# A change to a kernel

A Trainium2 kernel in raw Bass. Each change is traced through the code before it is run; then its result is given, and at the end why.

## The inputs

From the reference program:

~~~python
kernel_name = 'mk_conv_preact_d1_conv_nchw512_a931c7'
_drawn_inputs = setup_inputs
def setup_inputs(seed: int = 0):
    np.random.seed(seed)
    _w = jnp.asarray
    def _rec_inputs():
        import jax
        import jax.numpy as jnp
        _gk = jax.random.key(seed)
        x = -7.109e-05 + 0.9999 * jax.random.normal(jax.random.fold_in(_gk, 1), (8, 512, 128, 128), jnp.float32)
        return x
    x = _rec_inputs()
    def _L0_conv_setup():
        import jax, jax.numpy as jnp
        import numpy as np
        GROUPS = 32
        C = 512
        CG = C // GROUPS
        B, H, W = (8, 128, 128)
        EPS = 1e-05
        def _gn(x, w, b):
            m = jnp.mean(x, axis=(2, 3), keepdims=True)
            v = jnp.mean((x - m) ** 2, axis=(2, 3), keepdims=True)
            xn = (x - m) * jax.lax.rsqrt(v + EPS)
            return xn * w[None, :, None, None] + b[None, :, None, None]
        def _conv1x1(x, w, b):
            return jnp.einsum('nchw,oc->nohw', x, w) + b[None, :, None, None]
        key = jax.random.key(seed)
        ks = jax.random.split(key, 12)
        s = lambda k, shape: jax.random.normal(k, shape, dtype=jnp.float32) * 0.05
        return {'x': jax.random.normal(ks[0], (B, C, H, W), dtype=jnp.float32), 'w_cc': s(ks[1], (CG, 2 * CG)), 'b_cc': s(ks[2], (CG,)), 'gn1_w': jnp.ones((CG,), jnp.float32), 'gn1_b': jnp.zeros((CG,), jnp.float32), 'w_s1': s(ks[3], (CG, CG)), 'b_s1': s(ks[4], (CG,)), 'w_ph': s(ks[5], (CG, CG)), 'b_ph': s(ks[6], (CG,)), 'w_pw': s(ks[7], (CG, CG)), 'b_pw': s(ks[8], (CG,)), 'w_s3': s(ks[9], (CG, CG, 3, 3)), 'b_s3': s(ks[10], (CG,)), 'gn2_w': jnp.ones((CG,), jnp.float32), 'gn2_b': jnp.zeros((CG,), jnp.float32)}
    _L0_conv_all = _L0_conv_setup()
    _L0_conv_in = {k: v for k, v in _L0_conv_all.items() if k in ('w_cc', 'b_cc', 'gn1_w', 'gn1_b', 'w_s1', 'b_s1', 'w_ph', 'b_ph', 'w_pw', 'b_pw', 'w_s3', 'b_s3', 'gn2_w', 'gn2_b', )}
    del _L0_conv_all
    return {
        "x": x,
        "L0_conv_w_cc": _L0_conv_in["w_cc"],
        "L0_conv_b_cc": _L0_conv_in["b_cc"],
        "L0_conv_gn1_w": _L0_conv_in["gn1_w"],
        "L0_conv_gn1_b": _L0_conv_in["gn1_b"],
        "L0_conv_w_s1": _L0_conv_in["w_s1"],
        "L0_conv_b_s1": _L0_conv_in["b_s1"],
        "L0_conv_w_ph": _L0_conv_in["w_ph"],
        "L0_conv_b_ph": _L0_conv_in["b_ph"],
        "L0_conv_w_pw": _L0_conv_in["w_pw"],
        "L0_conv_b_pw": _L0_conv_in["b_pw"],
        "L0_conv_w_s3": _L0_conv_in["w_s3"],
        "L0_conv_b_s3": _L0_conv_in["b_s3"],
        "L0_conv_gn2_w": _L0_conv_in["gn2_w"],
        "L0_conv_gn2_b": _L0_conv_in["gn2_b"],
    }
def setup_inputs(seed=0):
    import zlib
    import numpy as np
    out = dict(_drawn_inputs(seed))
    spreads = {'L0_conv_gn1_w': (1.0, 0.2),
     'L0_conv_gn1_b': (0.0, 0.8),
     'L0_conv_gn2_w': (1.0, 0.6),
     'L0_conv_gn2_b': (0.0, 0.8)}
    factors = {'L0_conv_w_s1': 22.983,
     'L0_conv_b_s1': 8.0,
     'L0_conv_w_ph': 8.0,
     'L0_conv_b_ph': 8.0,
     'L0_conv_w_pw': 8.0,
     'L0_conv_b_pw': 8.0,
     'L0_conv_b_s3': 64.0}
    for name, (base, spread) in spreads.items():
        noise = np.random.default_rng([zlib.crc32(name.encode()), seed]).standard_normal(out[name].shape)
        drawn = base * np.exp(spread * noise) if base else spread * noise
        out[name] = jnp.asarray(drawn.astype(out[name].dtype))
    for name, factor in factors.items():
        out[name] = (out[name] * factor).astype(out[name].dtype)
    return out
~~~

## The kernel

This version passes the check below. Parts that the changes do not touch are left out, as marked.

~~~python
from contextlib import ExitStack
import concourse.bass as bass
from concourse import mybir
F32 = mybir.dt.float32
BF16 = mybir.dt.bfloat16
ALU = mybir.AluOpType
ACT = mybir.ActivationFunctionType
AX_X = mybir.AxisListType.X
P = 128
N, C, HT, W = 8, 512, 128, 128
CG = 16
RB = P // CG
NB = HT // RB
GROUPS = N * C // CG
PIX = HT * W
WP = W + 2
UNITS = GROUPS // 2
XS = 4
EPS = 1e-5
KW = 3
HALO = 2 * CG * KW
HALF = 2
BB = 4
RUN = (NB - 2) * WP + W
W_LOADS = 6
PER = 4
def conv_attention(nc, x, by_channel, wconv, same_channel, row_masks, halo_mask, out):
    x_g = x.rearrange("n (g c) (b r) w -> (n g) r c b w", c=CG, r=RB)
    out_g = out.rearrange("n (g c) (b r) w -> (n g) r c b w", c=CG, r=RB)
    with ExitStack() as ctx:
        def sb(name, shape, dt=F32):
            return ctx.enter_context(nc.sbuf_tensor(name, shape, dt))
        def psum(name, shape):
            return ctx.enter_context(nc.psum_tensor(name, shape, F32))
        def sem(name):
            return ctx.enter_context(nc.semaphore(name))
        xt = sb("xt", [P, XS, 2, NB, W])
        gated = sb("gated", [P, 2, 2, NB, WP])
        halo = sb("halo", [HALO, 2, 2, NB * WP])
        sp_buf = sb("sp_buf", [P, 4, NB, W])
        junk = sb("junk", [P, 3, NB * W], BF16)
        weights = sb("weights", [P, by_channel.shape[1]])
        whalo_in = sb("whalo_in", [HALO, CG])
        masks = sb("masks", [P, 3, RB])
        hmask = sb("hmask", [HALO, RB])
        mask_pix = sb("mask_pix", [P, RB])
        W_conv = sb("W_conv", [P, KW, P])
        w_part = sb("w_part", [P, 2, KW, P])
        W_halo = sb("W_halo", [HALO, P])
        W_s1h = sb("W_s1h", [P, P])
        W_s1w = sb("W_s1w", [P, P])
        W_rows = sb("W_rows", [P, P])
# ... lines 53 to 59 left out
        M_chan = sb("M_chan", [P, P])
        S_chan = sb("S_chan", [P, P])
        sums = sb("sums", [P, 2, 2, NB])
# ... lines 63 to 73 left out
        negm = sb("negm", [P, 4, 2])
# ... lines 75 to 81 left out
        cgate = sb("cgate", [P, 2, 2])
        kfac = sb("kfac", [P, 4, 2])
        consts = sb("consts", [P, 8])
        ssum2 = sb("ssum2", [P, 4, 2])
        share2 = sb("share2", [P, 4, 2])
        negm2 = sb("negm2", [P, 4])
        ssq2 = sb("ssq2", [P, 4])
        var2_e = sb("var2_e", [P, 4])
        rstd2 = sb("rstd2", [P, 4])
        scale2 = sb("scale2", [P, 4])
        bias2 = sb("bias2", [P, 4])
        conv_ps = psum("conv_ps", [P, 2, HALF * BB, W])
        norm_ps = psum("norm_ps", [P, 512])
        pos_ps = psum("pos_ps", [P, 512])
        gn2_ps = psum("gn2_ps", [P, 512])
        cw_ps = psum("cw_ps", [P, 512])
        w_in = sem("w_in")
        w_dve = sem("w_dve")
        w_pe = sem("w_pe")
        w_pool = sem("w_pool")
        x_in = [[sem(f"x_in{s}{j}") for j in range(2)] for s in range(XS)]
        halo_in = [[sem(f"halo_in{s}{j}") for j in range(2)] for s in range(2)]
        stored = [sem(f"stored{s}") for s in range(4)]
        sums_done = sem("sums_done")
        tot_done = sem("tot_done")
# ... lines 107 to 120 left out
        mod_done = sem("mod_done")
        conv_mm = sem("conv_mm")
        evac = sem("evac")
        mean2_mm = sem("mean2_mm")
        maxima_mm = sem("maxima_mm")
        negm2_done = sem("negm2_done")
        sq2_done = sem("sq2_done")
# ... lines 128 to 138 left out
        cgn = sem("cgn")
        cgate_done = sem("cgate_done")
        kfac_done = sem("kfac_done")
        def later(n, first):
            return not isinstance(n, int) or n >= first
        def real(u):
            return not isinstance(u, int) or 0 <= u < UNITS
        def turns(eng, body):
            first, last = 1, (UNITS - 4) // PER
            for t in range(-3, first * PER):
                body(t, t % PER)
            with eng.Fori(first, last) as turn:
                for q in range(PER):
                    body(turn * PER + q, q)
            for t in range(last * PER, UNITS + 1):
                body(t, t % PER)
# ... lines 155 to 160 left out
        wconv_rep = wconv_rep.rearrange("p (kw kh o) -> p kw kh o", kw=KW, kh=3)
        V = {n: vec[:, i:i + 1] for i, n in enumerate(_VECS)}
        MAXIMA = slice(2, 2 + 2 * RB)
        VAR2 = slice(2, 3)
        block = ctx.enter_context(nc.Block())
        @block.sync
        def _(sp):
            sp.dma_start(weights[:].rearrange("p k -> p () k"), by_channel.rearrange("c k -> c () k").to_broadcast(
                [CG, RB, by_channel.shape[1]])).then_inc(w_in, 16)
            hv = wconv.rearrange("c (kw kh o) -> (c kw) kh o", kw=KW, kh=3)
            sp.dma_start(whalo_in[0:HALO // 2, :], hv[:, 0, :]).then_inc(w_in, 16)
            sp.dma_start(whalo_in[HALO // 2:HALO, :], hv[:, 2, :]).then_inc(w_in, 16)
            sp.dma_start(S_chan[:, :], same_channel).then_inc(w_in, 16)
            sp.dma_start(masks[:], row_masks).then_inc(w_in, 16)
            sp.dma_start(hmask[:, :], halo_mask).then_inc(w_in, 16)
            def body(t, q):
                u, s = t - 1, (q - 1) % XS
                v, vs = t + 3, (q + 3) % XS
                h, hs = t + 1, (q + 1) % 2
                def group(rows, n):
                    size = CG * PIX
                    at = n * size if isinstance(n, int) else sp.snap(n * size)
                    first = rows[0, 0]
                    return [bass.AP(tensor=first.tensor, offset=at + r * W, ap=[list(d) for d in first.ap])
                            for r in range(RB)]
                def load(j):
                    if real(v):
                        come = group(x_g, 2 * v + j)
                        if later(v, XS):
                            sp.wait_ge(final, 2 * (v - XS) + j + 1)
                        for r in range(RB):
                            sp.dma_start(xt[r:P:RB, vs, j], come[r]).then_inc(x_in[vs][j], 16)
                def store(j):
                    if real(u):
                        g = 2 * (s % 2) + j
                        to = group(out_g, 2 * u + j)
                        sp.wait_ge(final, 2 * u + j + 1)
                        for r in range(RB):
                            sp.dma_start(to[r], sp_buf[r:P:RB, g]).then_inc(stored[g], 16)
                def halo_rows(j):
                    if real(h):
                        flat = gated[:, hs, j].rearrange("p b w -> p (b w)")
                        sp.wait_ge(mod_done, 2 * h + j + 1)
                        for side in range(2):
                            row = RB - 1 if side == 0 else 0
                            src = flat[row:P:RB, 0:NB * WP]
                            at = 0 if side == 0 else WP
                            shifts = bass.AP(tensor=src.tensor, offset=src.offset + at,
                                             ap=[list(src.ap[0]), [1, KW], [1, RUN]])
                            to = WP if side == 0 else 0
                            sp.dma_start(halo[side * CG * KW:(side + 1) * CG * KW, hs, j, to:to + RUN],
                                         shifts).then_inc(halo_in[hs][j], 16)
                load(0)
                store(0)
                halo_rows(0)
                halo_rows(1)
                load(1)
                store(1)
            turns(sp, body)
            for g in range(4):
                sp.wait_ge(stored[g], 16 * RB * (GROUPS // 4))
        @block.gpsimd
        def _(pool):
            nc.gpsimd.memset(M_all[:, :], 1.0 / (CG * PIX)).then_inc(w_pool, 1)
            for i, value in enumerate((-0.5, 1.0 / (NB * W), 1.0, EPS)):
                nc.gpsimd.memset(consts[:, 2 * i:2 * i + 2], value).then_inc(w_pool, 1)
            nc.gpsimd.memset(halo[:], 0.0).then_inc(w_pool, 1)
            pool.wait_ge(w_pool, 6)
            pool.wait_ge(w_in, 16 * W_LOADS)
            def rstd2_power(u, s, j):
                g = 2 * (s % 2) + j
# ... lines 232 to 269 left out
            def gate_products(u, s, j):
                d = s % 2
                if j == 0:
                    pool.wait_ge(ghr_done, u + 1)
                    pool.wait_ge(gates_done, 4 * u + 4)
                    if later(u, 2):
                        pool.wait_ge(conv_mm, 4 * (u - 2) + 4)
                nc.gpsimd.tensor_tensor(gated[:, d, j, :, 1:1 + W],
                                        gate_w[:, d, j].unsqueeze(1).to_broadcast([P, NB, W]),
                                        gate_hr[:, d, j].unsqueeze(2).to_broadcast([P, NB, W]),
                                        ALU.mult).then_inc(gp_done, 1)
# ... lines 281 to 307 left out
        @block.scalar
        def _(act):
            act.wait_ge(w_in, 16 * W_LOADS)
            act.wait_ge(w_pool, 6)
            def evacuate(u, s, h):
                j, k = h // 2, h % 2
                g = 2 * (s % 2) + j
                act.wait_ge(conv_mm, 4 * u + h + 1)
                if k == 0:
                    if later(u, 2):
                        act.wait_ge(stored[g], 8 * RB * (u - s % 2))
                nc.scalar.activation(sp_buf[:, g, k * 8:k * 8 + 8], conv_ps[:, h % 2], ACT.Identity,
                                     bias=V["b_s3"], accum_out=ssum2[:, g, k:k + 1]).then_inc(evac, 1)
            def square2(u, s, j):
                g = 2 * (s % 2) + j
                n = 2 * u + j
                if j == 0:
                    act.wait_ge(mean2_mm, 2 * u + 1)
                else:
                    act.wait_ge(mean2_mm, 2 * u + 2)
                if later(n, 4):
                    act.wait_ge(sig2, n - 3)
                nc.scalar.activation(share2[:, g], gn2_ps[:, 0:2], ACT.Copy, scale=-1.0,
                                     accum_out=negm2[:, g:g + 1]).then_inc(negm2_done, 1)
                act.wait_ge(negm2_done, n + 1)
                act.wait_ge(evac, 2 * n + 2)
                if later(n, 1):
                    act.wait_ge(sq2_done, n)
                nc.scalar.activation(junk[:, 2], sp_buf[:, g].rearrange("p b w -> p (b w)"), ACT.Square,
                                     bias=negm2[:, g:g + 1], accum_out=ssq2[:, g:g + 1]).then_inc(sq2_done, 1)
            def variance2(u, s, j):
                g = 2 * (s % 2) + j
                n = 2 * u + j
                act.wait_ge(var2_mm, n + 1)
                if later(n, 4):
                    act.wait_ge(rstd2_done, n - 3)
                nc.scalar.activation(var2_e[:, g:g + 1], gn2_ps[:, VAR2], ACT.Identity,
                                     bias=consts[:, 6:7]).then_inc(var2_done, 1)
            def spatial_gate(u, s, j):
                g = 2 * (s % 2) + j
                n = 2 * u + j
                act.wait_ge(rstd2_done, n + 1)
                if later(n, 4):
                    act.wait_ge(sig2, n - 3)
                nc.scalar.activation(scale2[:, g:g + 1], rstd2[:, g:g + 1], ACT.Copy,
                                     scale=V["gn2_w"]).then_inc(aff2, 1)
                act.wait_ge(aff2, 2 * n + 1)
                nc.scalar.activation(bias2[:, g:g + 1], negm2[:, g:g + 1], ACT.Identity,
                                     scale=scale2[:, g:g + 1], bias=V["gn2_b"]).then_inc(aff2, 1)
                act.wait_ge(aff2, 2 * n + 2)
                act.wait_ge(sq2_done, n + 1)
                flat = sp_buf[:, g].rearrange("p b w -> p (b w)")
                nc.scalar.activation(flat, flat, ACT.Sigmoid, scale=scale2[:, g:g + 1],
                                     bias=bias2[:, g:g + 1]).then_inc(sig2, 1)
            def body(t, q):
                a, sa = t + 1, (q + 1) % XS
                da = sa % 2
                b, sb_ = t - 1, (q - 1) % XS
                if real(b):
                    evacuate(b, sb_, 3)
                if real(a):
                    act.wait_ge(mean_mm, a + 1)
                    if later(a, 4):
# ... lines 371 to 377 left out
                        nc.scalar.activation(junk[:, j], xt[:, sa, j].rearrange("p b w -> p (b w)"), ACT.Square,
                                             bias=negm[:, sa, j:j + 1],
                                             accum_out=ssq[:, da, j:j + 1]).then_inc(sq_done, 1)
                if real(b):
                    square2(b, sb_, 1)
                if real(t):
                    evacuate(t, q, 0)
                if real(a):
                    pos = pos_ps[:, 0:2 * (NB + W)].rearrange("p (j n) -> p j n", j=2)
                    act.wait_ge(pos_mm, a + 1)
# ... lines 388 to 393 left out
                    for j in range(2):
                        nc.scalar.activation(gate_w[:, da, j], pos[:, j, NB:NB + W], ACT.Sigmoid,
                                             scale=rstd[:, sa, j:j + 1], bias=b_pos[:, 1:2]).then_inc(gates_done, 1)
                if real(b):
                    variance2(b, sb_, 1)
                if real(t):
                    evacuate(t, q, 1)
                if real(b):
                    spatial_gate(b, sb_, 1)
                if real(t):
                    square2(t, q, 0)
                if real(t):
                    evacuate(t, q, 2)
                    variance2(t, q, 0)
                    spatial_gate(t, q, 0)
                if real(a):
                    act.wait_ge(cgn, 9 * a + 9)
                    if later(a, 2):
                        act.wait_ge(kfac_done, a - 1)
# ... lines 413 to 415 left out
        def _(dve):
            made = [0]
            def link(ins):
                made[0] += 1
                ins.then_inc(w_dve, 1)
                dve.wait_ge(w_dve, made[0])
            dve.wait_ge(w_in, 16 * W_LOADS)
            def expand(dst, rep, mask, parts=P):
                link(nc.vector.tensor_tensor(dst.rearrange("p (o r) -> p o r", r=RB),
                                             rep.unsqueeze(2).to_broadcast([parts, CG, RB]),
                                             mask.unsqueeze(1).to_broadcast([parts, CG, RB]), ALU.mult))
            for kw in range(KW):
                expand(W_conv[:, kw], wconv_rep[:, kw, 1], masks[:, 1])
                for i, kh in enumerate((0, 2)):
                    expand(w_part[:, i, kw], wconv_rep[:, kw, kh], masks[:, kh])
                    link(nc.vector.tensor_tensor(W_conv[:, kw], W_conv[:, kw], w_part[:, i, kw], ALU.add))
            expand(W_halo[:, :], whalo_in[:, :], hmask[:, :], HALO)
            expand(W_s1h[:, :], ws1_rep[:, :], masks[:, 1])
            expand(W_ph[:, :], wph_rep[:, :], masks[:, 1])
            expand(W_pw[:, :], wpw_rep[:, :], masks[:, 1])
            expand(W_gmp[:, :], wcc_rep[:, 1], masks[:, 1])
            for dst, rep in ((W_s1w, ws1_rep[:, :]), (W_gap, wcc_rep[:, 0])):
                link(nc.vector.tensor_scalar(dst[:, :].rearrange("p (o r) -> p o r", r=RB),
                                             rep.unsqueeze(2).to_broadcast([P, CG, RB]), 1.0 / RB, None, ALU.mult))
            link(nc.vector.tensor_scalar(M_chan[:, :], S_chan[:, :], 1.0 / PIX, None, ALU.mult))
            link(nc.vector.tensor_scalar(mask_pix[:, :], masks[:, 1], float(PIX), None, ALU.mult))
            dve.wait_ge(w_pe, 1)
            link(nc.vector.tensor_copy(W_rows_m[:, :], pos_ps[:, 0:P]))
            link(nc.vector.tensor_copy(W_cols_m[:, :], pos_ps[:, P:2 * P]))
            link(nc.vector.tensor_scalar(W_rows[:, :], pos_ps[:, 0:P], 1.0 / W, None, ALU.mult))
            link(nc.vector.tensor_scalar(W_cols[:, :], pos_ps[:, P:2 * P], 1.0 / NB, None, ALU.mult))
            link(nc.vector.tensor_tensor(b_pos[:, :], pos_ps[:, 2 * P:2 * P + 2], vec[:, 4:6], ALU.add))
            for s in range(2):
                for col in (0, WP - 1):
                    link(nc.vector.memset(gated[:, s, :, :, col:col + 1], 0.0))
            def finish(u, s, j):
                g = 2 * (s % 2) + j
                n = 2 * u + j
# ... lines 454 to 460 left out
            def body(t, q):
# ... lines 462 to 487 left out
                def modulate(j):
                    if real(a):
                        dve.wait_ge(gp_done, 2 * a + j + 1)
                        nc.vector.scalar_tensor_tensor(gated[:, da, j, :, 1:1 + W], xt[:, sa, j],
                                                       negm[:, sa, j:j + 1], gated[:, da, j, :, 1:1 + W],
                                                       ALU.add, ALU.mult).then_inc(mod_done, 1)
                row_sums(0)
                if real(a):
# ... lines 496 to 540 left out
            turns(dve, body)
        @block.tensor
        def _(pe):
            pe.wait_ge(w_dve, 24)
            nc.tensor.matmul(pos_ps[:, 0:P], W_s1h[:, :], W_ph[:, :], start=True, stop=True)
            nc.tensor.matmul(pos_ps[:, P:2 * P], W_s1w[:, :], W_pw[:, :], start=True, stop=True)
            nc.tensor.matmul(pos_ps[:, 2 * P:2 * P + 1], W_ph[:, :], V["b_s1"], start=True, stop=True)
            nc.tensor.matmul(pos_ps[:, 2 * P + 1:2 * P + 2], W_pw[:, :], V["b_s1"], start=True,
                             stop=True).then_inc(w_pe, 1)
            pe.wait_ge(w_dve, 29)
            pe.wait_ge(w_pool, 6)
            pos = pos_ps[:, 0:2 * (NB + W)].rearrange("p (j n) -> p j n", j=2)
            def mm(ps, lhsT, rhs, start=True, stop=True):
                return nc.tensor.matmul(ps, lhsT, rhs, start=start, stop=stop)
            def body(t, q):
# ... lines 556 to 558 left out
                def mean():
                    if real(a):
                        pe.wait_ge(tot_done, a + 1)
                        if later(a, 1):
                            pe.wait_ge(var_done, a)
                        mm(norm_ps[:, 0:2], M_all[:, :], tot[:, da]).then_inc(mean_mm, 1)
                def maxima():
                    if real(a):
                        pe.wait_ge(mxx_done, a + 1)
                        if later(a, 1):
                            pe.wait_ge(ch_done, a)
                        mm(cw_ps[:, MAXIMA], M_chan[:, :], maxima_in[:, da]).then_inc(maxima_mm, 1)
                def mean2(u, s, j):
                    if real(u):
                        n = 2 * u + j
                        pe.wait_ge(evac, 2 * n + 2)
                        if later(n, 1):
                            pe.wait_ge(var2_done, n)
                        mm(gn2_ps[:, 0:2], M_chan[:, :], ssum2[:, 2 * (s % 2) + j]).then_inc(mean2_mm, 1)
                def var2(u, s, j):
                    if real(u):
                        g = 2 * (s % 2) + j
                        n = 2 * u + j
                        pe.wait_ge(sq2_done, n + 1)
                        pe.wait_ge(negm2_done, n + 1)
                        mm(gn2_ps[:, VAR2], M_chan[:, :], ssq2[:, g:g + 1]).then_inc(var2_mm, 1)
                def variance():
                    if real(a):
                        pe.wait_ge(sq_done, 2 * a + 2)
                        pe.wait_ge(negm_done, a + 1)
                        mm(norm_ps[:, 2:4], M_all[:, :], ssq[:, da]).then_inc(var_mm, 1)
                def positions():
                    if real(a):
                        pe.wait_ge(sums_done, 2 * a + 2)
                        pe.wait_ge(fold4_done, 2 * a + 2)
                        pe.wait_ge(negm_done, a + 1)
                        if later(a, 1):
                            pe.wait_ge(gates_done, 4 * a)
                        shift = negm[:, sa].unsqueeze(2)
                        mm(pos[:, :, 0:NB], W_rows[:, :], sums[:, da], stop=False)
                        mm(pos[:, :, 0:NB], W_rows_m[:, :], shift.to_broadcast([P, 2, NB]), start=False)
                        for i in range(4):
                            mm(pos[:, :, NB:NB + W], W_cols[:, :], fold4[:, da, :, i], start=i == 0, stop=False)
                        mm(pos[:, :, NB:NB + W], W_cols_m[:, :], shift.to_broadcast([P, 2, W]),
                           start=False).then_inc(pos_mm, 1)
                def channel():
                    if real(a):
                        pe.wait_ge(cin, 3 * a + 3)
                        pe.wait_ge(gmx_done, a + 1)
                        mm(cw_ps[:, 0:2], W_gap[:, :], gap_n[:, da], stop=False)
                        mm(cw_ps[:, 0:2], W_gmp[:, :], gmx_n[:, da], start=False).then_inc(ch_mm, 1)
                def conv(h, first, last):
                    if not real(t):
                        return
                    j, k = h // 2, h % 2
                    d = q % 2
                    if first == 0:
                        pe.wait_ge(mod_done, 2 * t + j + 1)
                        if later(4 * t + h, 2):
                            pe.wait_ge(evac, 4 * t + h - 1)
                    for i in range(first, last):
                        w, bank = i // 2, i % 2
                        band = (2 * k + bank) * BB
                        o = conv_ps[:, h % 2, bank * BB:(bank + 1) * BB]
                        if w < KW:
                            mm(o, W_conv[:, w], gated[:, d, j, band:band + BB, w:w + W],
                               start=w == 0, stop=False)
                        else:
                            if bank == 0:
                                pe.wait_ge(halo_in[d][j], 16 * (t - d) + 32)
                            rows = halo[:, d, j].rearrange("p (b w) -> p b w", w=WP)
                            ins = mm(o, W_halo[:, :], rows[:, band:band + BB, 0:W], start=False)
                    if last == 8:
                        ins.then_inc(conv_mm, 1)
                mean()
                conv(0, 0, 2)
                maxima()
                conv(0, 2, 4)
                mean2(b, sb_, 1)
                conv(0, 4, 7)
                variance()
                conv(0, 7, 8)
                positions()
                conv(1, 0, 1)
                var2(b, sb_, 1)
                conv(1, 1, 7)
                channel()
                conv(1, 7, 8)
                conv(2, 0, 3)
                mean2(t, q, 0)
                conv(2, 3, 8)
                conv(3, 0, 4)
                var2(t, q, 0)
                conv(3, 4, 8)
            turns(pe, body)
_VECS = ["b_cc", "gn1_w", "gn1_b", "b_s1", "b_ph", "b_pw", "b_s3", "gn2_w", "gn2_b"]
def kernel(**inputs):
    import numpy as np
    import concourse.bacc as bacc
    from concourse.bass_utils import run_bass_kernel_spmd
    def get(name):
        return np.asarray(inputs["L0_conv_" + name])
    r = np.arange(P) % RB
    o = np.arange(RB)
    same_channel = (np.arange(P)[:, None] // RB == np.arange(P)[None, :] // RB).astype(np.float32)
    row_masks = np.stack([o[None, :] == (r[:, None] + 1 - kh) for kh in range(3)], 1).astype(np.float32)
    halo_mask = np.zeros((HALO, RB), np.float32)
    halo_mask[:HALO // 2, 0] = 1
    halo_mask[HALO // 2:, RB - 1] = 1
    wconv = get("w_s3").transpose(1, 3, 2, 0).reshape(CG, KW * 3 * CG)
    arrays = {
        "x": np.asarray(inputs["x"]),
        "by_channel": np.concatenate([get("w_cc").reshape(CG, 2, CG).transpose(2, 1, 0).reshape(CG, 2 * CG),
                                      wconv, get("w_s1"), get("w_ph").T, get("w_pw").T,
                                      np.stack([get(n) for n in _VECS], 1)], 1),
        "wconv": wconv,
        "same_channel": same_channel,
        "row_masks": row_masks.reshape(P, 3 * RB),
        "halo_mask": halo_mask,
    }
    arrays = {f"in_{n}": np.ascontiguousarray(a) for n, a in arrays.items()}
    nc = bacc.Bacc("TRN2", target_bir_lowering=False, num_devices=1)
    t = {n[3:]: nc.dram_tensor(n, a.shape, mybir.dt.from_np(a.dtype), kind="ExternalInput").ap()
         for n, a in arrays.items()}
    out = nc.dram_tensor("out_0", (N, C, HT, W), F32, kind="ExternalOutput").ap()
    conv_attention(nc, t["x"], t["by_channel"], t["wconv"],
                   t["same_channel"], t["row_masks"], t["halo_mask"], out)
    res = run_bass_kernel_spmd(nc, [arrays], core_ids=[0])
    return res.results[0]["out_0"]
~~~

## The check

Each version is built for the chip and then run in the instruction-level simulator with its race detector on. The run must end, and the outputs must be finite and agree with the reference within bounds. A version can fail by a data race, a semaphore race, a deadlock, NaN or inf, wrong values, a read of memory that it has not written, or a refusal by the build. The simulator fills memory that was never written with NaN and refuses most reads of bytes that still belong to an earlier tile.

## Change 1, to the kernel above

~~~diff
--- before.py
+++ after.py
@@ -18,13 +18,14 @@
 XS = 4
 EPS = 1e-5
 KW = 3
-HALO = 2 * CG * KW
-HALF = 2
 BB = 4
-RUN = (NB - 2) * WP + W
-W_LOADS = 6
+BANKS = NB // BB
+PAIRS = RB // 2
+QUAD = 2 * CG
+ROW_TILE = P // 2
+W_LOADS = 3
 PER = 4
-def conv_attention(nc, x, by_channel, wconv, same_channel, row_masks, halo_mask, out):
+def conv_attention(nc, x, by_channel, same_channel, row_masks, out):
     x_g = x.rearrange("n (g c) (b r) w -> (n g) r c b w", c=CG, r=RB)
     out_g = out.rearrange("n (g c) (b r) w -> (n g) r c b w", c=CG, r=RB)
     with ExitStack() as ctx:
@@ -35,18 +36,14 @@
         def sem(name):
             return ctx.enter_context(nc.semaphore(name))
         xt = sb("xt", [P, XS, 2, NB, W])
-        gated = sb("gated", [P, 2, 2, NB, WP])
-        halo = sb("halo", [HALO, 2, 2, NB * WP])
+        gated = sb("gated", [P, 2, 2, NB + 2, WP])
         sp_buf = sb("sp_buf", [P, 4, NB, W])
         junk = sb("junk", [P, 3, NB * W], BF16)
         weights = sb("weights", [P, by_channel.shape[1]])
-        whalo_in = sb("whalo_in", [HALO, CG])
         masks = sb("masks", [P, 3, RB])
-        hmask = sb("hmask", [HALO, RB])
         mask_pix = sb("mask_pix", [P, RB])
         W_conv = sb("W_conv", [P, KW, P])
         w_part = sb("w_part", [P, 2, KW, P])
-        W_halo = sb("W_halo", [HALO, P])
         W_s1h = sb("W_s1h", [P, P])
         W_s1w = sb("W_s1w", [P, P])
         W_rows = sb("W_rows", [P, P])
@@ -82,15 +79,15 @@
         cgate = sb("cgate", [P, 2, 2])
         kfac = sb("kfac", [P, 4, 2])
         consts = sb("consts", [P, 8])
-        ssum2 = sb("ssum2", [P, 4, 2])
-        share2 = sb("share2", [P, 4, 2])
+        ssum2 = sb("ssum2", [P, 4, BANKS])
+        share2 = sb("share2", [P, 4, BANKS])
         negm2 = sb("negm2", [P, 4])
         ssq2 = sb("ssq2", [P, 4])
         var2_e = sb("var2_e", [P, 4])
         rstd2 = sb("rstd2", [P, 4])
         scale2 = sb("scale2", [P, 4])
         bias2 = sb("bias2", [P, 4])
-        conv_ps = psum("conv_ps", [P, 2, HALF * BB, W])
+        conv_ps = psum("conv_ps", [P, BANKS, BB, W])
         norm_ps = psum("norm_ps", [P, 512])
         pos_ps = psum("pos_ps", [P, 512])
         gn2_ps = psum("gn2_ps", [P, 512])
@@ -100,7 +97,6 @@
         w_pe = sem("w_pe")
         w_pool = sem("w_pool")
         x_in = [[sem(f"x_in{s}{j}") for j in range(2)] for s in range(XS)]
-        halo_in = [[sem(f"halo_in{s}{j}") for j in range(2)] for s in range(2)]
         stored = [sem(f"stored{s}") for s in range(4)]
         sums_done = sem("sums_done")
         tot_done = sem("tot_done")
@@ -121,6 +117,9 @@
         mod_done = sem("mod_done")
         conv_mm = sem("conv_mm")
         evac = sem("evac")
+        bank_free = sem("bank_free")
+        upper_mm = sem("upper_mm")
+        upper_ready = sem("upper_ready")
         mean2_mm = sem("mean2_mm")
         maxima_mm = sem("maxima_mm")
         negm2_done = sem("negm2_done")
@@ -139,6 +138,9 @@
         cgn = sem("cgn")
         cgate_done = sem("cgate_done")
         kfac_done = sem("kfac_done")
+        def row_partitions(r):
+            at = QUAD * (r // 2) + r % 2
+            return slice(at, QUAD * (r // 2 + 1), 2)
         def later(n, first):
             return not isinstance(n, int) or n >= first
         def real(u):
@@ -161,22 +163,16 @@
         wconv_rep = wconv_rep.rearrange("p (kw kh o) -> p kw kh o", kw=KW, kh=3)
         V = {n: vec[:, i:i + 1] for i, n in enumerate(_VECS)}
         MAXIMA = slice(2, 2 + 2 * RB)
-        VAR2 = slice(2, 3)
+        VAR2 = slice(BANKS, BANKS + 1)
         block = ctx.enter_context(nc.Block())
         @block.sync
         def _(sp):
-            sp.dma_start(weights[:].rearrange("p k -> p () k"), by_channel.rearrange("c k -> c () k").to_broadcast(
-                [CG, RB, by_channel.shape[1]])).then_inc(w_in, 16)
-            hv = wconv.rearrange("c (kw kh o) -> (c kw) kh o", kw=KW, kh=3)
-            sp.dma_start(whalo_in[0:HALO // 2, :], hv[:, 0, :]).then_inc(w_in, 16)
-            sp.dma_start(whalo_in[HALO // 2:HALO, :], hv[:, 2, :]).then_inc(w_in, 16)
+            sp.dma_start(weights[:, :], by_channel).then_inc(w_in, 16)
             sp.dma_start(S_chan[:, :], same_channel).then_inc(w_in, 16)
             sp.dma_start(masks[:], row_masks).then_inc(w_in, 16)
-            sp.dma_start(hmask[:, :], halo_mask).then_inc(w_in, 16)
             def body(t, q):
                 u, s = t - 1, (q - 1) % XS
                 v, vs = t + 3, (q + 3) % XS
-                h, hs = t + 1, (q + 1) % 2
                 def group(rows, n):
                     size = CG * PIX
                     at = n * size if isinstance(n, int) else sp.snap(n * size)
@@ -189,31 +185,16 @@
                         if later(v, XS):
                             sp.wait_ge(final, 2 * (v - XS) + j + 1)
                         for r in range(RB):
-                            sp.dma_start(xt[r:P:RB, vs, j], come[r]).then_inc(x_in[vs][j], 16)
+                            sp.dma_start(xt[row_partitions(r), vs, j], come[r]).then_inc(x_in[vs][j], 16)
                 def store(j):
                     if real(u):
                         g = 2 * (s % 2) + j
                         to = group(out_g, 2 * u + j)
                         sp.wait_ge(final, 2 * u + j + 1)
                         for r in range(RB):
-                            sp.dma_start(to[r], sp_buf[r:P:RB, g]).then_inc(stored[g], 16)
-                def halo_rows(j):
-                    if real(h):
-                        flat = gated[:, hs, j].rearrange("p b w -> p (b w)")
-                        sp.wait_ge(mod_done, 2 * h + j + 1)
-                        for side in range(2):
-                            row = RB - 1 if side == 0 else 0
-                            src = flat[row:P:RB, 0:NB * WP]
-                            at = 0 if side == 0 else WP
-                            shifts = bass.AP(tensor=src.tensor, offset=src.offset + at,
-                                             ap=[list(src.ap[0]), [1, KW], [1, RUN]])
-                            to = WP if side == 0 else 0
-                            sp.dma_start(halo[side * CG * KW:(side + 1) * CG * KW, hs, j, to:to + RUN],
-                                         shifts).then_inc(halo_in[hs][j], 16)
+                            sp.dma_start(to[r], sp_buf[row_partitions(r), g]).then_inc(stored[g], 16)
                 load(0)
                 store(0)
-                halo_rows(0)
-                halo_rows(1)
                 load(1)
                 store(1)
             turns(sp, body)
@@ -224,8 +205,7 @@
             nc.gpsimd.memset(M_all[:, :], 1.0 / (CG * PIX)).then_inc(w_pool, 1)
             for i, value in enumerate((-0.5, 1.0 / (NB * W), 1.0, EPS)):
                 nc.gpsimd.memset(consts[:, 2 * i:2 * i + 2], value).then_inc(w_pool, 1)
-            nc.gpsimd.memset(halo[:], 0.0).then_inc(w_pool, 1)
-            pool.wait_ge(w_pool, 6)
+            pool.wait_ge(w_pool, 5)
             pool.wait_ge(w_in, 16 * W_LOADS)
             def rstd2_power(u, s, j):
                 g = 2 * (s % 2) + j
@@ -273,8 +253,8 @@
                     pool.wait_ge(ghr_done, u + 1)
                     pool.wait_ge(gates_done, 4 * u + 4)
                     if later(u, 2):
-                        pool.wait_ge(conv_mm, 4 * (u - 2) + 4)
-                nc.gpsimd.tensor_tensor(gated[:, d, j, :, 1:1 + W],
+                        pool.wait_ge(conv_mm, 8 * (u - 2) + 8)
+                nc.gpsimd.tensor_tensor(gated[:, d, j, 1:1 + NB, 1:1 + W],
                                         gate_w[:, d, j].unsqueeze(1).to_broadcast([P, NB, W]),
                                         gate_hr[:, d, j].unsqueeze(2).to_broadcast([P, NB, W]),
                                         ALU.mult).then_inc(gp_done, 1)
@@ -308,15 +288,15 @@
         @block.scalar
         def _(act):
             act.wait_ge(w_in, 16 * W_LOADS)
-            act.wait_ge(w_pool, 6)
-            def evacuate(u, s, h):
-                j, k = h // 2, h % 2
+            act.wait_ge(w_pool, 5)
+            def evacuate(u, s, n):
+                j, k = n // BANKS, n % BANKS
                 g = 2 * (s % 2) + j
-                act.wait_ge(conv_mm, 4 * u + h + 1)
+                act.wait_ge(conv_mm, 8 * u + n + 1)
                 if k == 0:
                     if later(u, 2):
                         act.wait_ge(stored[g], 8 * RB * (u - s % 2))
-                nc.scalar.activation(sp_buf[:, g, k * 8:k * 8 + 8], conv_ps[:, h % 2], ACT.Identity,
+                nc.scalar.activation(sp_buf[:, g, k * BB:(k + 1) * BB], conv_ps[:, k], ACT.Identity,
                                      bias=V["b_s3"], accum_out=ssum2[:, g, k:k + 1]).then_inc(evac, 1)
             def square2(u, s, j):
                 g = 2 * (s % 2) + j
@@ -327,10 +307,10 @@
                     act.wait_ge(mean2_mm, 2 * u + 2)
                 if later(n, 4):
                     act.wait_ge(sig2, n - 3)
-                nc.scalar.activation(share2[:, g], gn2_ps[:, 0:2], ACT.Copy, scale=-1.0,
+                nc.scalar.activation(share2[:, g], gn2_ps[:, 0:BANKS], ACT.Copy, scale=-1.0,
                                      accum_out=negm2[:, g:g + 1]).then_inc(negm2_done, 1)
                 act.wait_ge(negm2_done, n + 1)
-                act.wait_ge(evac, 2 * n + 2)
+                act.wait_ge(evac, BANKS * (n + 1))
                 if later(n, 1):
                     act.wait_ge(sq2_done, n)
                 nc.scalar.activation(junk[:, 2], sp_buf[:, g].rearrange("p b w -> p (b w)"), ACT.Square,
@@ -364,7 +344,7 @@
                 da = sa % 2
                 b, sb_ = t - 1, (q - 1) % XS
                 if real(b):
-                    evacuate(b, sb_, 3)
+                    evacuate(b, sb_, 7)
                 if real(a):
                     act.wait_ge(mean_mm, a + 1)
                     if later(a, 4):
@@ -378,10 +358,11 @@
                         nc.scalar.activation(junk[:, j], xt[:, sa, j].rearrange("p b w -> p (b w)"), ACT.Square,
                                              bias=negm[:, sa, j:j + 1],
                                              accum_out=ssq[:, da, j:j + 1]).then_inc(sq_done, 1)
+                if real(t):
+                    evacuate(t, q, 0)
+                    evacuate(t, q, 1)
                 if real(b):
                     square2(b, sb_, 1)
-                if real(t):
-                    evacuate(t, q, 0)
                 if real(a):
                     pos = pos_ps[:, 0:2 * (NB + W)].rearrange("p (j n) -> p j n", j=2)
                     act.wait_ge(pos_mm, a + 1)
@@ -394,18 +375,21 @@
                     for j in range(2):
                         nc.scalar.activation(gate_w[:, da, j], pos[:, j, NB:NB + W], ACT.Sigmoid,
                                              scale=rstd[:, sa, j:j + 1], bias=b_pos[:, 1:2]).then_inc(gates_done, 1)
+                if real(t):
+                    evacuate(t, q, 2)
                 if real(b):
                     variance2(b, sb_, 1)
                 if real(t):
-                    evacuate(t, q, 1)
+                    evacuate(t, q, 3)
                 if real(b):
                     spatial_gate(b, sb_, 1)
                 if real(t):
+                    evacuate(t, q, 4)
                     square2(t, q, 0)
-                if real(t):
-                    evacuate(t, q, 2)
+                    evacuate(t, q, 5)
                     variance2(t, q, 0)
                     spatial_gate(t, q, 0)
+                    evacuate(t, q, 6)
                 if real(a):
                     act.wait_ge(cgn, 9 * a + 9)
                     if later(a, 2):
@@ -420,23 +404,27 @@
                 ins.then_inc(w_dve, 1)
                 dve.wait_ge(w_dve, made[0])
             dve.wait_ge(w_in, 16 * W_LOADS)
-            def expand(dst, rep, mask, parts=P):
-                link(nc.vector.tensor_tensor(dst.rearrange("p (o r) -> p o r", r=RB),
-                                             rep.unsqueeze(2).to_broadcast([parts, CG, RB]),
-                                             mask.unsqueeze(1).to_broadcast([parts, CG, RB]), ALU.mult))
+            def expand(dst, rep, mask):
+                by_row = mask.rearrange("p (q t) -> p q t", t=2)
+                for pair in range(PAIRS):
+                    link(nc.vector.tensor_tensor(
+                        dst[:, QUAD * pair:QUAD * (pair + 1)].rearrange("p (o t) -> p o t", t=2),
+                        rep.unsqueeze(2).to_broadcast([P, CG, 2]),
+                        by_row[:, pair].unsqueeze(1).to_broadcast([P, CG, 2]), ALU.mult))
             for kw in range(KW):
                 expand(W_conv[:, kw], wconv_rep[:, kw, 1], masks[:, 1])
                 for i, kh in enumerate((0, 2)):
                     expand(w_part[:, i, kw], wconv_rep[:, kw, kh], masks[:, kh])
                     link(nc.vector.tensor_tensor(W_conv[:, kw], W_conv[:, kw], w_part[:, i, kw], ALU.add))
-            expand(W_halo[:, :], whalo_in[:, :], hmask[:, :], HALO)
             expand(W_s1h[:, :], ws1_rep[:, :], masks[:, 1])
             expand(W_ph[:, :], wph_rep[:, :], masks[:, 1])
             expand(W_pw[:, :], wpw_rep[:, :], masks[:, 1])
             expand(W_gmp[:, :], wcc_rep[:, 1], masks[:, 1])
             for dst, rep in ((W_s1w, ws1_rep[:, :]), (W_gap, wcc_rep[:, 0])):
-                link(nc.vector.tensor_scalar(dst[:, :].rearrange("p (o r) -> p o r", r=RB),
-                                             rep.unsqueeze(2).to_broadcast([P, CG, RB]), 1.0 / RB, None, ALU.mult))
+                for pair in range(PAIRS):
+                    link(nc.vector.tensor_scalar(
+                        dst[:, QUAD * pair:QUAD * (pair + 1)].rearrange("p (o t) -> p o t", t=2),
+                        rep.unsqueeze(2).to_broadcast([P, CG, 2]), 1.0 / RB, None, ALU.mult))
             link(nc.vector.tensor_scalar(M_chan[:, :], S_chan[:, :], 1.0 / PIX, None, ALU.mult))
             link(nc.vector.tensor_scalar(mask_pix[:, :], masks[:, 1], float(PIX), None, ALU.mult))
             dve.wait_ge(w_pe, 1)
@@ -445,9 +433,7 @@
             link(nc.vector.tensor_scalar(W_rows[:, :], pos_ps[:, 0:P], 1.0 / W, None, ALU.mult))
             link(nc.vector.tensor_scalar(W_cols[:, :], pos_ps[:, P:2 * P], 1.0 / NB, None, ALU.mult))
             link(nc.vector.tensor_tensor(b_pos[:, :], pos_ps[:, 2 * P:2 * P + 2], vec[:, 4:6], ALU.add))
-            for s in range(2):
-                for col in (0, WP - 1):
-                    link(nc.vector.memset(gated[:, s, :, :, col:col + 1], 0.0))
+            link(nc.vector.memset(gated[:].rearrange("p s j b w -> p (s j b w)"), 0.0))
             def finish(u, s, j):
                 g = 2 * (s % 2) + j
                 n = 2 * u + j
@@ -488,8 +474,8 @@
                 def modulate(j):
                     if real(a):
                         dve.wait_ge(gp_done, 2 * a + j + 1)
-                        nc.vector.scalar_tensor_tensor(gated[:, da, j, :, 1:1 + W], xt[:, sa, j],
-                                                       negm[:, sa, j:j + 1], gated[:, da, j, :, 1:1 + W],
+                        nc.vector.scalar_tensor_tensor(gated[:, da, j, 1:1 + NB, 1:1 + W], xt[:, sa, j],
+                                                       negm[:, sa, j:j + 1], gated[:, da, j, 1:1 + NB, 1:1 + W],
                                                        ALU.add, ALU.mult).then_inc(mod_done, 1)
                 row_sums(0)
                 if real(a):
@@ -541,14 +527,14 @@
             turns(dve, body)
         @block.tensor
         def _(pe):
-            pe.wait_ge(w_dve, 24)
+            pe.wait_ge(w_dve, 68)
             nc.tensor.matmul(pos_ps[:, 0:P], W_s1h[:, :], W_ph[:, :], start=True, stop=True)
             nc.tensor.matmul(pos_ps[:, P:2 * P], W_s1w[:, :], W_pw[:, :], start=True, stop=True)
             nc.tensor.matmul(pos_ps[:, 2 * P:2 * P + 1], W_ph[:, :], V["b_s1"], start=True, stop=True)
             nc.tensor.matmul(pos_ps[:, 2 * P + 1:2 * P + 2], W_pw[:, :], V["b_s1"], start=True,
                              stop=True).then_inc(w_pe, 1)
-            pe.wait_ge(w_dve, 29)
-            pe.wait_ge(w_pool, 6)
+            pe.wait_ge(w_dve, 74)
+            pe.wait_ge(w_pool, 5)
             pos = pos_ps[:, 0:2 * (NB + W)].rearrange("p (j n) -> p j n", j=2)
             def mm(ps, lhsT, rhs, start=True, stop=True):
                 return nc.tensor.matmul(ps, lhsT, rhs, start=start, stop=stop)
@@ -571,10 +557,10 @@
                 def mean2(u, s, j):
                     if real(u):
                         n = 2 * u + j
-                        pe.wait_ge(evac, 2 * n + 2)
+                        pe.wait_ge(evac, BANKS * (n + 1))
                         if later(n, 1):
                             pe.wait_ge(var2_done, n)
-                        mm(gn2_ps[:, 0:2], M_chan[:, :], ssum2[:, 2 * (s % 2) + j]).then_inc(mean2_mm, 1)
+                        mm(gn2_ps[:, 0:BANKS], M_chan[:, :], ssum2[:, 2 * (s % 2) + j]).then_inc(mean2_mm, 1)
                 def var2(u, s, j):
                     if real(u):
                         g = 2 * (s % 2) + j
@@ -607,49 +593,60 @@
                         pe.wait_ge(gmx_done, a + 1)
                         mm(cw_ps[:, 0:2], W_gap[:, :], gap_n[:, da], stop=False)
                         mm(cw_ps[:, 0:2], W_gmp[:, :], gmx_n[:, da], start=False).then_inc(ch_mm, 1)
-                def conv(h, first, last):
-                    if not real(t):
-                        return
-                    j, k = h // 2, h % 2
-                    d = q % 2
-                    if first == 0:
-                        pe.wait_ge(mod_done, 2 * t + j + 1)
-                        if later(4 * t + h, 2):
-                            pe.wait_ge(evac, 4 * t + h - 1)
-                    for i in range(first, last):
-                        w, bank = i // 2, i % 2
-                        band = (2 * k + bank) * BB
-                        o = conv_ps[:, h % 2, bank * BB:(bank + 1) * BB]
-                        if w < KW:
-                            mm(o, W_conv[:, w], gated[:, d, j, band:band + BB, w:w + W],
-                               start=w == 0, stop=False)
-                        else:
-                            if bank == 0:
-                                pe.wait_ge(halo_in[d][j], 16 * (t - d) + 32)
-                            rows = halo[:, d, j].rearrange("p (b w) -> p b w", w=WP)
-                            ins = mm(o, W_halo[:, :], rows[:, band:band + BB, 0:W], start=False)
-                    if last == 8:
-                        ins.then_inc(conv_mm, 1)
+                def tiles(u, d, n, half, kw, start):
+                    j, k = n // BANKS, n % BANKS
+                    for o in range(PAIRS):
+                        band = 1 + BB * k
+                        if half == 1 and o == 0:
+                            band -= 1
+                        if half == 0 and o == PAIRS - 1:
+                            band += 1
+                        rows = slice(ROW_TILE * half, ROW_TILE * (half + 1))
+                        cols = slice(QUAD * o, QUAD * (o + 1))
+                        ins = mm(conv_ps[cols, k], W_conv[rows, kw, cols],
+                                 gated[rows, d, j, band:band + BB, kw:kw + W], start=start and kw == 0,
+                                 stop=not start and kw == KW - 1)
+                    return ins
+                def slot(n, first=0, last=KW):
+                    if real(t) and first == 0:
+                        if n % BANKS == 0:
+                            pe.wait_ge(mod_done, 2 * t + n // BANKS + 1)
+                        if later(8 * t + n, BANKS):
+                            pe.wait_ge(evac, 8 * t + n - BANKS + 1)
+                        pe.sem_inc(bank_free, 1)
+                    for kw in range(first, last):
+                        if real(t):
+                            ins = tiles(t, q % 2, n, 0, kw, True)
+                            if kw == KW - 1:
+                                ins.then_inc(upper_mm, 1)
+                        if real(t) if n > 0 else real(b):
+                            if kw == 0:
+                                pe.wait_ge(upper_mm, 8 * t + n)
+                                pe.sem_inc(upper_ready, 1)
+                            if n > 0:
+                                ins = tiles(t, q % 2, n - 1, 1, kw, False)
+                            else:
+                                ins = tiles(b, sb_ % 2, 7, 1, kw, False)
+                            if kw == KW - 1:
+                                ins.then_inc(conv_mm, 1)
                 mean()
-                conv(0, 0, 2)
                 maxima()
-                conv(0, 2, 4)
+                slot(0)
+                slot(1)
                 mean2(b, sb_, 1)
-                conv(0, 4, 7)
+                positions()
+                slot(2)
+                slot(3, 0, 1)
                 variance()
-                conv(0, 7, 8)
-                positions()
-                conv(1, 0, 1)
+                channel()
+                slot(3, 1, KW)
+                slot(4)
                 var2(b, sb_, 1)
-                conv(1, 1, 7)
-                channel()
-                conv(1, 7, 8)
-                conv(2, 0, 3)
+                slot(5)
                 mean2(t, q, 0)
-                conv(2, 3, 8)
-                conv(3, 0, 4)
+                slot(6)
+                slot(7)
                 var2(t, q, 0)
-                conv(3, 4, 8)
             turns(pe, body)
 _VECS = ["b_cc", "gn1_w", "gn1_b", "b_s1", "b_ph", "b_pw", "b_s3", "gn2_w", "gn2_b"]
 def kernel(**inputs):
@@ -658,30 +655,25 @@
     from concourse.bass_utils import run_bass_kernel_spmd
     def get(name):
         return np.asarray(inputs["L0_conv_" + name])
-    r = np.arange(P) % RB
+    p = np.arange(P)
+    c, r = p % QUAD // 2, 2 * (p // QUAD) + p % 2
     o = np.arange(RB)
-    same_channel = (np.arange(P)[:, None] // RB == np.arange(P)[None, :] // RB).astype(np.float32)
-    row_masks = np.stack([o[None, :] == (r[:, None] + 1 - kh) for kh in range(3)], 1).astype(np.float32)
-    halo_mask = np.zeros((HALO, RB), np.float32)
-    halo_mask[:HALO // 2, 0] = 1
-    halo_mask[HALO // 2:, RB - 1] = 1
+    same_channel = (c[:, None] == c[None, :]).astype(np.float32)
+    row_masks = np.stack([o[None, :] == (r[:, None] + 1 - kh) % RB for kh in range(3)], 1).astype(np.float32)
     wconv = get("w_s3").transpose(1, 3, 2, 0).reshape(CG, KW * 3 * CG)
     arrays = {
         "x": np.asarray(inputs["x"]),
         "by_channel": np.concatenate([get("w_cc").reshape(CG, 2, CG).transpose(2, 1, 0).reshape(CG, 2 * CG),
                                       wconv, get("w_s1"), get("w_ph").T, get("w_pw").T,
-                                      np.stack([get(n) for n in _VECS], 1)], 1),
-        "wconv": wconv,
+                                      np.stack([get(n) for n in _VECS], 1)], 1)[c],
         "same_channel": same_channel,
         "row_masks": row_masks.reshape(P, 3 * RB),
-        "halo_mask": halo_mask,
     }
     arrays = {f"in_{n}": np.ascontiguousarray(a) for n, a in arrays.items()}
     nc = bacc.Bacc("TRN2", target_bir_lowering=False, num_devices=1)
     t = {n[3:]: nc.dram_tensor(n, a.shape, mybir.dt.from_np(a.dtype), kind="ExternalInput").ap()
          for n, a in arrays.items()}
     out = nc.dram_tensor("out_0", (N, C, HT, W), F32, kind="ExternalOutput").ap()
-    conv_attention(nc, t["x"], t["by_channel"], t["wconv"],
-                   t["same_channel"], t["row_masks"], t["halo_mask"], out)
+    conv_attention(nc, t["x"], t["by_channel"], t["same_channel"], t["row_masks"], out)
     res = run_bass_kernel_spmd(nc, [arrays], core_ids=[0])
     return res.results[0]["out_0"]
~~~

### Trace

1. Hunks in order.
- Constants: BANKS=4, PAIRS=4, QUAD=32, ROW_TILE=64, W_LOADS=3.
- `gated` gains two pad bands; halo buffers and `halo_in` go; `ssum2`, `share2` get 4 columns; `conv_ps` is [P,4,4,128], one bank per k.
- New semaphores `bank_free`, `upper_mm`, `upper_ready`; `row_partitions`; VAR2 = column 4.
- Sync: three weight loads, new partition slices, `halo_rows` removed.
- Pool: `w_pool` 5, `conv_mm` in eights, interior bands.
- Scalar: `evacuate` per bank, new order in `body`.
- Vector: `expand` per pair, one whole memset of `gated`.
- Tensor: `w_dve` 68/74, `tiles` and `slot` replace `conv`, new order.
- Host: permuted layout, masks modulo RB.

2. Counts. `w_in`: three DMAs, 48 = 16·W_LOADS. `w_pool`: 1+4 memsets = 5. `w_dve`: per kw 3·4+2 = 14, so 42; four expands 16, total 58; 2·4 scalars, 66; `M_chan`, `mask_pix`, 68. Five links give 73 and the memset 74. Both PE waits match.

3. Layout. Partition p = 32·(r//2)+2c+r%2; r=3 gives slice(33,64,2), 16 partitions. `expand` fills column 32·pair+2o+t from mask row 2·pair+t, the same order. Half 0 holds rows 0-3, half 1 rows 4-7. Output row 0 with kh=0 takes input row 7 (mask (7+1)%8=0): half 1, o=0, `band -= 1`. Output rows 0,1 need nothing else from half 1. Output row 7 with kh=2 takes row 0: half 0, o=3, `band += 1`. Bands run 0..17 of 18. Pad bands and columns are zeroed by the memset, which precedes `w_dve` 74. The arithmetic agrees. SBUF shrinks: halo's 33280 bytes go and `gated` grows 4160.

4. PSUM writes. Each `start` covers one quadrant (`cols`), so the four groups of a bank are independent. Can two row tiles write one bank at once? The Trainium skill, "PSUM — Partial Sum Buffer", forbids that without synchronisation. In slot(n) half 0 writes bank n%4 and half 1 bank (n-1)%4. Half 1 waits `upper_mm` ≥ 8t+n, the completion of that bank's half 0. Half 0 rewrites a bank only after `evac` ≥ 8t+n-3, which follows `conv_mm`. The 128-row matmuls between slots write other banks. The waits close this.

5. Semaphore arithmetic. At t=0, slot(0): real(b) false; `upper_mm` reaches 1. slot(1): waits `upper_mm` 1, `conv_mm` reaches 1, evacuate(0,0) waits 1. At turn t, slot(n) raises `conv_mm` to 8t+n, and evacuate(t,m) needs 8t+m+1, that is slot(m+1). evacuate(b,7) needs slot(0) of turn t. At t=128 slot(0) waits `upper_mm` 1024 and gives `conv_mm` 1024 = 8·127+8. `bank_free` and `upper_ready` are never waited on.

6. Does the new order form a cycle? PE order per turn: mean, maxima, slot0, slot1, mean2(b,1), positions, slot2, slot3a, `variance()`, channel, and so on. Previously `variance()` preceded `positions()`. It now comes after. ACT order: evacuate(b,7), mean part and Squares, evacuate 0, 1, square2(b,1), then `act.wait_ge(pos_mm, a + 1)`, omitted lines 388-393, and the `gate_w` Sigmoid with `scale=rstd[:, sa, j:j + 1]`. By its name and by the parallel chain `var2_mm`, `var2_done`, `rstd2_done`, `rstd` for unit a depends on `var_mm` ≥ a+1, from `variance()`. The wait lines are left out; the printed lines show only the read of `rstd`.

7. What stands before `variance()` on PE? slot(1) needs `conv_mm` for nothing, only `evac` ≥ 8t-2 (evacuate(b,5), previous turn). slot(2) waits `evac` ≥ 8t-1, evacuate(b,6), previous turn. slot(3,0,1) waits `evac` ≥ 8t, evacuate(b,7), first on ACT this turn. All come before the gate section. But ACT's evacuate(t,1) needs `conv_mm` 8t+2, raised in slot(2). On PE slot(2) stands after `mean2(b, sb_, 1)` and `positions()`.

8. `mean2(b,1)`, n=2t-1: waits `evac` ≥ 8t (evacuate(b,7), met) and `var2_done` ≥ 2t-1 (variance2(b,0), previous turn, met). `positions()` waits `sums_done`, `fold4_done` (producers left out), `negm_done` ≥ a+1 (named with the mean part, ahead of the Squares that read `negm`) and `gates_done` ≥ 4a (previous turn). None visibly needs ACT beyond evacuate(t,1), so slot(2) runs. `variance()` waits `sq_done` 2a+2, raised before evacuate(t,0). `var_mm` therefore arrives without the gate section. The producer of `var_done` is left out; if it sits on ACT in lines 388-393, `var_mm` is available by then.

9. Later in the turn. PE: channel, slot3b, slot4, var2(b,1), slot5, mean2(t,0), slot6, slot7, var2(t,0). ACT: evacuate 2 needs slot3b (`conv_mm` 8t+3), which follows `channel()`; that waits `cin`, `gmx_done`, whose producers are left out. Next on ACT is variance2(b,1), waiting `var2_mm` ≥ 2t, from var2(b,1), after slot(4). slot(4) waits `evac` ≥ 8t+1 (met) and `mod_done` ≥ 2t+2, modulate(1) of the previous Vector turn. var2(b,1) waits `sq2_done` 2t, from square2(b,1), met. evacuate 3 needs slot4. slot5 waits `evac` 8t+2. mean2(t,0) waits `evac` 8t+4 and `var2_done` 2t, both earlier on ACT. evacuate 4 needs slot5; square2(t,0) needs mean2(t,0); evacuate 5 needs slot6, which waits `evac` 8t+3. variance2(t,0) needs var2(t,0), after slot7, which waits `evac` 8t+4. evacuate 6 needs slot7. No printed cycle.

10. One unseen dependency: `channel()` now runs before slot3b and var2(b,1). If its inputs sit on Pool or Vector behind `rstd2_power(b,1)` or `finish(b,1)`, a cycle forms. In the passing order `channel()` came after var2(b,1). Now it comes before, and variance2(b,1) on ACT needs PE past `channel()`. Both Pool and Vector bodies are left out, so this stays open. `variance()` also moved behind `positions()`, and `fold4_done` may lie behind work needing `var_mm`; equally unseen.

11. Bank sharing of `gn2_ps`. mean2(n) waits `var2_done` n, after ACT's read of column 4; square2(n-1) read columns 0:4 before var2(n-1) by `negm2_done`. var2 waits `negm2_done` n+1. For `norm_ps`, variance waits `negm_done`. `cw_ps`: maxima then channel keep their waits. `ssum2` rewrite: evacuate(u,k) overwrites columns read by mean2 of unit u-2, and ACT waited `mean2_mm` for it in square2. Ordered.

12. `gated` reuse. Pool waits `conv_mm` ≥ 8(u-2)+8, the last half-1 read of unit u-2, raised in slot(0) of turn u-1. The Trainium skill, "TensorE: Matmul & The Clock Gate", states that matmuls finish in program order, so earlier reads are covered. gate_products(u) also waits `gates_done` 4u+4 from ACT's turn u-1, later than that slot. The removed `halo_rows` takes only `mod_done` waits on SP, which guarded halo copies alone.

13. Legality. Row tiles start at 0 or 64 for both operands, outputs at 0/32/64/96, 512 fp32 columns in one bank; that skill page allows these positions. It mentions a hardware bug for column quadrant 3 in the xbus table, yet reports 4×4 tiling measured. PSUM stays 8 banks. The memset covers 9360 elements per partition as one run. `accum_out` columns 0..3 are all written before mean2 reads them, by `evac` ≥ 4(n+1).

14. Weighing. No printed line gives a certain fault. The riskiest new access is half 1 accumulating into a bank that half 0 wrote, closed by `pe.wait_ge(upper_mm, 8 * t + n)`. The main residual risk is a deadlock through `channel()` moved ahead of var2(b,1), decided by unseen lines, then a build refusal of the tiling. The forecast is a pass.

Verdict before the run: it passes the check (chance of passing: 57 in 100).

### Result

The version passed the check. It also gave the right result on a Trainium2 chip.

## Why change 1 passed

A near version failed with a data race:

~~~text
PsumBankConflict: PSUM bank conflict (core 0): PE WRITE(conv_ps) and the earlier PE WRITE(conv_ps) both use PSUM bank 0, partitions 0-31, and nothing orders them: the earlier instruction is PE instruction #27 and engine PE is only synchronized with PE instructions through #16. PSUM collision: two Tensor Engine matmuls from different row tiles (stationary operands at SBUF partitions 0 and 64, tiling mode 64x32) write the same PSUM bank quadrant (partitions 0-31 and 0-31) without ordering. The PE array runs different row tiles of one tiling mode concurrently; on trn2 this is NRT error 1004 (PSUM_COLLISION) at 4 or more fp32 columns per matmul and silently wrong sums at 1-2 columns.
[cut]
~~~

From that version to this one:

~~~diff
--- before.py
+++ after.py
@@ -118,4 +118,7 @@
         conv_mm = sem("conv_mm")
         evac = sem("evac")
+        bank_free = sem("bank_free")
+        upper_mm = sem("upper_mm")
+        upper_ready = sem("upper_ready")
         mean2_mm = sem("mean2_mm")
         maxima_mm = sem("maxima_mm")
@@ -611,14 +614,20 @@
                         if later(8 * t + n, BANKS):
                             pe.wait_ge(evac, 8 * t + n - BANKS + 1)
+                        pe.sem_inc(bank_free, 1)
                     for kw in range(first, last):
                         if real(t):
-                            tiles(t, q % 2, n, 0, kw, True)
-                        if n > 0:
-                            if real(t):
+                            ins = tiles(t, q % 2, n, 0, kw, True)
+                            if kw == KW - 1:
+                                ins.then_inc(upper_mm, 1)
+                        if real(t) if n > 0 else real(b):
+                            if kw == 0:
+                                pe.wait_ge(upper_mm, 8 * t + n)
+                                pe.sem_inc(upper_ready, 1)
+                            if n > 0:
                                 ins = tiles(t, q % 2, n - 1, 1, kw, False)
-                        elif real(b):
-                            ins = tiles(b, sb_ % 2, 7, 1, kw, False)
-                    if last == KW and (real(t) if n > 0 else real(b)):
-                        ins.then_inc(conv_mm, 1)
+                            else:
+                                ins = tiles(b, sb_ % 2, 7, 1, kw, False)
+                            if kw == KW - 1:
+                                ins.then_inc(conv_mm, 1)
                 mean()
                 maxima()
~~~

The riskiest place is `tiles`: half 0 (stationary rows from partition 0) and half 1 (rows from partition 64) both write `conv_ps[cols, k]`. The rule comes from the Trainium skill, "PSUM — Partial Sum Buffer", and the message agrees: different row tiles of one tiling mode may not write the same quadrant of one bank at once, and program order on PE does not separate them.

The near version had no wait that holds a bank's half 1 until that bank's half 0 has finished. The message names bank 0, partitions 0-31, operands at partitions 0 and 64. The pair is likely half 0 of `slot(0)` and half 1 of bank 0 in `slot(1)` at t=0, both with o=0; the instruction ids do not name source lines. The passing kernel before the change needed no such wait, since its `W_conv[:, w]` and `W_halo[:, :]` both started at partition 0.

This version adds `ins.then_inc(upper_mm, 1)` on half 0's last matmul and `pe.wait_ge(upper_mm, 8 * t + n)` before half 1. In `slot(1)` at t=0 the wait is for 1, the completion of bank 0's half 0. Half 0's later rewrite is held by `pe.wait_ge(evac, 8 * t + n - BANKS + 1)`. No printed line waits on `bank_free` or `upper_ready`; a run of this version without them is not shown.

The trace in hindsight. The forecast was right. Step 4 decided it: it stated the row-tile rule and closed the risk with the `upper_mm` wait that the near version lacks; step 5's values (1 at t=0, 1024 at t=128) recount. No step that bears on the verdict is false; step 7's "only `evac`" for slot(1) leaves out its `upper_mm` wait, which steps 4 and 5 do count. Step 6 inferred the `var_mm` to `rstd` chain from names, and steps 8, 9 and 10 rested on left-out producers of `fold4_done`, `cin` and `gmx_done`; "never waited on" in step 5 holds for printed lines only. The result settles both open doubts: moving `channel()` ahead of var2(b,1) and `variance()` behind `positions()` forms no cycle, and the build accepts the tiling of step 13, column 96 included.

To carry over. When a matmul accumulation is split into row tiles of one tiling mode that start at different SBUF partitions and write the same PSUM bank and quadrant, check that PE is ordered after the first tile before the second, for example by a semaphore increment on the first tile's last matmul and a PE wait on it, or by an explicit drain. Check the reverse order too, where the first tile rewrites the bank.
